# A change to a kernel

A Trainium2 kernel in Tile. Each change is traced through the code before it is run; then its result is given, and at the end why.

## The inputs

The reference program's inputs, by name, type and shape:

~~~text
x: float32 [2708, 128]
adj: float32 [2708, 2708]
L0_gnn_msg_w: float32 [128, 256]
L0_gnn_msg_b: float32 [128]
L0_gnn_upd_w: float32 [128, 256]
L0_gnn_upd_b: float32 [128]
L0_gnn_ln_w: float32 [128]
L0_gnn_ln_b: float32 [128]
L1_gnn_W_msg: float32 [128, 128]
L1_gnn_b_msg: float32 [128]
L1_gnn_W_q: float32 [128, 128]
L1_gnn_W_k: float32 [128, 128]
L1_gnn_gate_bias: float32 []
L1_gnn_W_upd: float32 [256, 128]
L1_gnn_b_upd: float32 [128]
L1_gnn_ln_gamma: float32 [128]
L1_gnn_ln_beta: float32 [128]
L2_gnn_W: float32 [128, 128]
L2_gnn_b: float32 [128]
L2_gnn_att_wl: float32 [128]
L2_gnn_att_wr: float32 [128]
L2_gnn_att_b: float32 [1]
L3_gnn_W: float32 [128, 128]
L3_gnn_b: float32 [128]
~~~

## The kernel

This version passes the check below. Parts that the changes do not touch are left out, as marked.

~~~python
import math
from contextlib import ExitStack
import numpy as np
import concourse.bass as bass
import concourse.tile as tile
from concourse import mybir
from concourse.masks import make_identity
from concourse._compat import with_exitstack
F32 = mybir.dt.float32
BF16 = mybir.dt.bfloat16
U32 = mybir.dt.uint32
AF = mybir.ActivationFunctionType
ALU = mybir.AluOpType
AX = mybir.AxisListType
PSUM = bass.MemoryType.PSUM
P = 128
BANK = 512
# ... lines 18 to 24 left out
def spans(start, stop, step):
    return [(a, min(a + step, stop)) for a in range(start, stop, step)]
@with_exitstack
def gnn_stack(ctx: ExitStack, tc: tile.TileContext, t, out: bass.AP):
    nc = tc.nc
    N, D = t["x"].shape
    assert D == P
    NT = -(-N // P)
    NFULL = N // P
    rows = [min(P, N - i * P) for i in range(NT)]
    adj, adjT = t["adj"], t["adjT"]
    const = ctx.enter_context(tc.tile_pool(name="const", bufs=1))
    keep = ctx.enter_context(tc.tile_pool(name="keep", bufs=1))
    ident = const.tile([P, P], F32, name="ident")
    make_identity(nc, ident)
# ... lines 40 to 56 left out
    if NFULL < NT:
        nc.sync.dma_start(out=x[:rows[-1], NT - 1, :], in_=t["x"][NFULL * P:, :])
    def wide(v, n=D):
        return v[:, :, None].to_broadcast([v.shape[0], v.shape[1], n])
    def over_tiles(r, n=NT, p=P):
        return r[:p, None, :].to_broadcast([p, n, r.shape[1]])
    def groups():
        g = [(a, b, P) for a, b in spans(0, NFULL, BANK // D)]
        if NFULL < NT:
            g.append((NFULL, NT, rows[-1]))
        return g
    class Values:
# ... lines 69 to 78 left out
        def mul(self, a, b):
            return self.tt(a, b, ALU.mult)
# ... lines 81 to 94 left out
        def sqrt(self, a):
            s = self.act(a, AF.Sqrt)
            q = self.mul(a, self.recip(s))
            return self.ts(self.add(s, q), 0.5, ALU.mult)
        def norm(self, sq):
            return self.sqrt(self.ts(sq, TINY * TINY, ALU.max))
        def shrink(self, n):
            return self.ts(self.recip(self.ts(n, TINY, ALU.max)), MAXNORM, ALU.mult, 1.0, ALU.min)
        def artanh_over(self, z):
            zc = self.ts(z, ZMAX, ALU.min)
            q = self.recip(self.ts(zc, -1.0, ALU.mult, 1.0, ALU.add))
            q = self.mul(self.ts(zc, 1.0, ALU.add), q)
            a = self.ts(self.act(q, AF.Ln), 0.5, ALU.mult)
            f = self.mul(a, self.recip(z))
            s = self.mul(z, z)
            p = self.ts(s, 1.0 / 9.0, ALU.mult, 1.0 / 7.0, ALU.add)
# ... lines 111 to 119 left out
    def scaled(dst, src, v):
        nc.vector.tensor_tensor(dst, src, wide(v), op=ALU.mult)
# ... lines 122 to 126 left out
    def normalize(dst, src, st, a, b, V):
        even, odd = st[:, a:b, 1], st[:, a:b, 4]
        d = V.tt(even, odd, ALU.subtract)
        q = V.new(d)
        nc.vector.scalar_tensor_tensor(q, d, 0.25, d, op0=ALU.mult, op1=ALU.mult)
        m = V.tt(st[:, a:b, 2], st[:, a:b, 5], ALU.add)
        nc.vector.scalar_tensor_tensor(q, m, 1.0 / D, q, op0=ALU.mult, op1=ALU.add)
        r = V.recip(V.sqrt(V.ts(q, LN_EPS, ALU.add)))
        mu = V.ts(V.tt(even, odd, ALU.add), 0.5, ALU.mult)
        off = V.new(d)
        nc.vector.scalar_tensor_tensor(off, mu, -1.0, r, op0=ALU.mult, op1=ALU.mult)
        for i in range(a, b):
            c = slice(i - a, i - a + 1)
            if i % 3 == 2:
                nc.scalar.activation(dst[:, i, :], src[:, i, :], AF.Identity, bias=off[:, c], scale=r[:, c])
            else:
                nc.vector.tensor_scalar(dst[:, i, :], src[:, i, :], r[:, c], off[:, c], op0=ALU.mult, op1=ALU.add)
    def resnorm(h, xb, g, st, V):
        st2 = V.pool.tile([P, NT, 6], F32, name=f"{V.tag}_st2")
        for a, b in runs():
            normalize(h, h, st, a, b, V)
            nc.vector.tensor_tensor(h[:, a:b, :], h[:, a:b, :], over_tiles(g, b - a), op=ALU.mult)
# ... lines 149 to 152 left out
    def transposed(dst, src, psum):
        for n, (a, b, r) in enumerate(groups()):
            ps = psum.tile([P, BANK], F32, name="ps")
            for i in range(a, b):
                nc.tensor.transpose(ps[:, (i - a) * P:(i - a) * P + r], src[:r, i, :], ident[:r, :r])
            w = (b - a - 1) * P + r
            (nc.scalar.copy if n % 2 else nc.vector.tensor_copy)(dst[:, a * P:a * P + w], ps[:, :w])
    def linear_T(dst, w, src, psum, bias=None):
        for a, b in spans(0, N, BANK):
            ps = psum.tile([P, BANK], F32, name="ps")
# ... lines 163 to 167 left out
    def sums(dst, a, b, r, terms, psum, bias):
        ps = psum.tile([P, BANK // D, D], F32, name="ps")
        for i in range(a, b):
            for k, (src, w) in enumerate(terms):
                nc.tensor.matmul(ps[:r, i - a, :], src[:, i * P:i * P + r], w,
                                 start=k == 0, stop=k == len(terms) - 1)
        nc.vector.tensor_tensor(dst, ps[:r, :b - a, :], over_tiles(bias, b - a, r), op=ALU.add)
    def linear_rows(dst, terms, psum, bias=None):
        nc.vector.memset(dst[:, NT - 1, :], 0.0)
        for a, b, r in groups():
            ps = psum.tile([P, BANK // D, D], F32, name="ps")
            for i in range(a, b):
                for k, (src, w) in enumerate(terms):
# ... lines 181 to 184 left out
            else:
                nc.vector.tensor_tensor(dst[:r, a:b, :], ps[:r, :b - a, :], over_tiles(bias, b - a, r), op=ALU.add)
    NB = 22
    JB = -(-N // NB)
    NFB = N // JB
    CAP, RG = 5, 25
    NC = P // RG
    LR = NC * RG
    LT = -(-N // LR)
    OV = 16
    EDGE = float(P)
    FP16 = mybir.dt.float16
    D_SCALE, A_SCALE = 2.0 ** 8, 2.0 ** 10
    HALF = P // 2
    HB = 8
    PB = BANK // P
    thirds = spans(0, NB, HB)
    def even(n):
        m = n // 16 * 16
        return [(0, m), (m, n)] if 0 < m < n else [(0, n)]
    with ExitStack() as l0:
        wp = l0.enter_context(tc.tile_pool(name="l0", bufs=1))
        aggT = wp.tile([P, LT * LR], F32, name="aggT")
        msg_s, msg_d = weight("L0_msg_wT", 0), weight("L0_msg_wT", P)
        upd_x, upd_a = weight("L0_upd_wT", 0), weight("L0_upd_wT", P)
        msg_b, msg_br = column("L0_gnn_msg_b"), across("L0_gnn_msg_b")
        upd_b, ln_w, ln_b = across("L0_gnn_upd_b"), across("L0_gnn_ln_w"), across("L0_gnn_ln_b")
        bad_n = wp.tile([1, 1], mybir.dt.int32, name="bad_n")
        with ExitStack() as msg:
            mp = msg.enter_context(tc.tile_pool(name="msg", bufs=1))
            dram = msg.enter_context(tc.tile_pool(name="tables", bufs=1, space=bass.MemoryType.DRAM))
            d_tab = dram.tile([NB * JB, D], F32, name="d_tab")
            s_tab = dram.tile([NT * P, D], F32, name="s_tab")
            sq_tab = dram.tile([2, NT * P, D], FP16, name="sq_tab")
            tri = mp.tile([JB, P], BF16, name="tri")
            one = mp.tile([P, RG], F32, name="one")
            nc.vector.tensor_add(one, ident[:, 0:RG], ident[:, RG:2 * RG])
            for k in range(2, CAP):
                nc.vector.tensor_add(one, one, ident[:, k * RG:(k + 1) * RG])
            same = mp.tile([P, P], FP16, name="same")
            nc.vector.memset(same, 0.0)
            nc.vector.tensor_copy(same[:2 * RG, :CAP * RG].rearrange("p (k i) -> p k i", k=CAP),
                                  one[:2 * RG, None, :].to_broadcast([2 * RG, CAP, RG]))
            nc.vector.tensor_copy(same[HALF:HALF + 2 * RG, :], same[:2 * RG, :])
            own = mp.tile([P, RG], F32, name="own")
            nc.vector.tensor_scalar(own, one, 1.0 / A_SCALE, None, op0=ALU.mult)
            spread = mp.tile([P, NC, 32], F32, name="spread")
            nc.vector.memset(spread, 0.0)
            fold = mp.tile([HALF, 32], F32, name="fold")
            nc.vector.tensor_add(fold, ident[:HALF, :32], ident[:HALF, 32:HALF])
            nc.vector.tensor_copy(spread[:, :, :RG], ident[:, :LR].rearrange("p (c i) -> p c i", c=NC))
            DA = D + RG
            dA = [mp.tile([JB, NB, NC, DA], FP16, name=f"dA{q}") for q in range(2)]
# ... lines 238 to 246 stand in the diff
                    out=trif[:, :JB], in_=trif[:, :JB], compare_op=ALU.is_gt, fill=0.0, base=0,
                    pattern=[[1, JB]], channel_multiplier=-1)
# ... lines 249 to 284 stand in the diff
                nc.gpsimd.memset(v[:, :, :, LR:], 0.0)
            for v in W_all:
                nc.gpsimd.memset(v, 0.0)
            lp = msg.enter_context(tc.tile_pool(name="load", bufs=3))
            ap_ = msg.enter_context(tc.tile_pool(name="rowsof", bufs=3))
            mk = msg.enter_context(tc.tile_pool(name="masks", bufs=2))
            sp = msg.enter_context(tc.tile_pool(name="ranks", bufs=3))
            op_ = msg.enter_context(tc.tile_pool(name="past", bufs=1))
            gp = msg.enter_context(tc.tile_pool(name="fetch", bufs=3))
            vp = msg.enter_context(tc.tile_pool(name="values", bufs=3))
            up = msg.enter_context(tc.tile_pool(name="sums", bufs=2))
            ep = msg.enter_context(tc.tile_pool(name="slots", bufs=5))
            p_misc = msg.enter_context(tc.tile_pool(name="ps_misc", bufs=1, space=PSUM))
            p_slot = msg.enter_context(tc.tile_pool(name="ps_slot", bufs=1, space=PSUM))
            p_out = msg.enter_context(tc.tile_pool(name="ps_out", bufs=1, space=PSUM))
            sl_all = [p_slot.tile([P, 2, BANK], F32, name=f"sl{n}") for n in range(3)]
            for v in sl_all:
# ... lines 302 to 307 stand in the diff
                    self.r = min(P, N - self.r0)
                    self.at, self.mask, self.rk, self.S = ([None for _ in thirds] for _ in range(4))
                    self.ps, self.ar, self.far, self.ix = {}, {}, {}, {}
                def when(self):
                    base = (self.t - 1) * NB
                    yield base + 8, self.load_s
                    for h, (b0, b1) in enumerate(thirds):
                        b = base + b0
                        yield b - 10, lambda h=h: self.load(h)
                        yield b - 1, lambda h=h: self.find(h)
                        at = (1, 3, 5, 7) if b1 - b0 == HB else (1, 2, 4, 5)
                        for n in range(2):
                            m = 2 * h + n
                            yield b + at[n], lambda h=h, n=n: self.rank(h, n)
                            yield b - 5 + 4 * n, lambda m=m: self.load_row(m)
                            yield b + at[2 + n], lambda m=m: self.rank_row(m)
                            yield b + at[2 + n], lambda m=m: self.past(m)
                            yield b + at[2 + n], lambda m=m: self.largest_of(m)
                        yield b + 9, lambda h=h: self.part0(h)
                        yield b + 10, lambda h=h: self.part1(h)
                        for k, wait in enumerate(((12, 13, 14, 15, 16), (8, 8, 9, 11, 11), (14, 15, 16, 17, 18))[h]):
# ... lines 329 to 334 stand in the diff
                        yield b + 2 + n * 9, lambda n=n: self.fetch(n)
# ... lines 336 to 345 stand in the diff
                        src = sq_tab[q, self.r0:self.r0 + LR, :].rearrange("(c i) d -> i c d", c=NC)
                        for k, (a, e) in enumerate(spans(0, NC, 3)):
                            p = k * HALF + q * RG
                            nc.sync.dma_start(out=self.s3[p:p + RG, :e - a, :], in_=src[:, a:e, :])
                def load(self, h):
                    r0, r = self.r0, self.r
                    a = self.at[h] = lp.tile([JB, HB, P], F32, name="at")
                    b0, b1 = thirds[h]
                    full = min(b1, NFB)
                    if r < P:
                        nc.vector.memset(a, 0.0)
                    elif full < b1:
                        nc.vector.memset(a[:, full - b0, :], 0.0)
                    src = adjT[b0 * JB:full * JB, r0:r0 + r].rearrange("(b p) i -> p b i", p=JB)
                    for p0, p1 in even(JB):
                        nc.sync.dma_start(out=a[p0:p1, :full - b0, :r], in_=src[p0:p1])
                    if full < b1:
                        for p0, p1 in even(N - NFB * JB):
                            nc.sync.dma_start(out=a[p0:p1, full - b0, :r],
                                              in_=adjT[NFB * JB + p0:NFB * JB + p1, r0:r0 + r])
                def find(self, h):
                    n = thirds[h][1] - thirds[h][0]
                    self.mask[h] = mk.tile([JB, HB, P], BF16, name="mask")
                    nc.vector.tensor_scalar(self.mask[h][:, :n, :], self.at[h][:, :n, :], 0.0, None,
                                            op0=ALU.not_equal)
                def rank(self, h, n):
                    if n == 0:
                        self.rk[h] = sp.tile([JB, HB, P], BF16, name="rk")
                    b = slice(n * PB, min((n + 1) * PB, thirds[h][1] - thirds[h][0]))
                    ps = p_misc.tile([P, PB, P], F32, name="ps")[:, :b.stop - b.start, :]
                    nc.tensor.matmul(ps, tri, self.mask[h][:, b, :], start=True, stop=True)
                    nc.scalar.copy(self.rk[h][:, b, :], ps[:JB])
                def group_adj(self, h):
                    n = thirds[h][1] - thirds[h][0]
                    return self.at[h][:, :n, :LR].rearrange("p b (c i) -> p b c i", c=NC)
                def part0(self, h):
                    nc.scalar.activation(dA[0][:, thirds[h][0]:thirds[h][1], :, D:], self.group_adj(h), AF.Copy,
                                         scale=A_SCALE)
                def part1(self, h):
                    b = slice(*thirds[h])
                    nc.vector.scalar_tensor_tensor(dA[1][:, b, :, D:], self.group_adj(h), A_SCALE,
                                                   dA[0][:, b, :, D:], op0=ALU.mult, op1=ALU.subtract)
                def slot(self, h, k):
# ... lines 389 to 391 left out
                    nc.vector.tensor_scalar(
                        self.S[h][:, :n, :, k * RG:(k + 1) * RG],
                        self.rk[h][:, :n, :LR].rearrange("p b (c i) -> p b c i", c=NC), EDGE + k, None,
                        op0=ALU.is_equal)
                def load_row(self, m):
                    b1 = min((m + 1) * PB, NB)
                    n_in = min(b1 * JB, N) - m * PB * JB
                    ar = self.ar[m] = ap_.tile([P, PB, JB], F32, name="ar")
                    if self.r < P:
                        nc.vector.memset(ar, 0.0)
                    elif n_in < (b1 - m * PB) * JB:
                        nc.vector.memset(ar.rearrange("p b j -> p (b j)")[:, n_in:(b1 - m * PB) * JB], 0.0)
                    nc.sync.dma_start(out=ar.rearrange("p b j -> p (b j)")[:self.r, :n_in],
                                      in_=adj[self.r0:self.r0 + self.r, m * PB * JB:m * PB * JB + n_in])
                def rank_row(self, m):
                    ps = self.ps[m] = p_misc.tile([P, PB, P], F32, name="ps")
                    for b in range(m * PB, min((m + 1) * PB, NB)):
                        nc.tensor.matmul(ps[:, b % PB, :JB + 1], self.mask[b // HB][:, b % HB, :], tri[:, :JB + 1],
                                         start=True, stop=True)
                def past(self, m):
                    if m == 0:
                        self.o = op_.tile([P, NB, JB], F32, name="o")
                        self.cand = vp.tile([P, NB // 2, 8], F32, name="cand")
                        self.count = vp.tile([P, NB], F32, name="count")
                    b = slice(m * PB, min((m + 1) * PB, NB))
                    n = b.stop - b.start
                    nc.vector.scalar_tensor_tensor(self.o[:, b, :], self.ps[m][:, :n, :JB], EDGE + CAP,
                                                   self.ar[m][:, :n, :], op0=ALU.is_ge, op1=ALU.mult)
                    nc.vector.tensor_scalar(self.count[:, b], self.ps[m][:, :n, JB], -float(CAP), 0.0,
                                            op0=ALU.add, op1=ALU.max)
                def largest_of(self, m):
                    for b in range(m * PB, min((m + 1) * PB, NB), 2):
                        nc.vector.max(self.cand[:, b // 2, :], self.o[:, b:b + 2, :].rearrange("p b j -> p (b j)"))
                def largest(self):
                    c = self.cand.rearrange("p g e -> p (g e)")
                    self.v = vp.tile([P, OV], F32, name="v")
                    for e in range(0, OV, 8):
                        nc.vector.max(self.v[:, e:e + 8], c)
                        if e + 8 < OV:
                            nc.vector.match_replace(c, self.v[:, e:e + 8], c, 0.0)
                def check(self):
                    some = vp.tile([P, OV], F32, name="some")
                    twin = vp.tile([P, OV], F32, name="twin")
                    n = vp.tile([P, 3], F32, name="n")
                    nc.vector.tensor_scalar(some, self.v, 0.0, None, op0=ALU.is_gt)
                    nc.vector.tensor_tensor(twin[:, 1:], self.v[:, 1:], self.v[:, :OV - 1], op=ALU.is_equal)
                    nc.vector.tensor_tensor(twin[:, 1:], twin[:, 1:], some[:, 1:], op=ALU.mult)
# ... lines 439 to 441 left out
                    nc.vector.tensor_tensor(n[:, 2:3], n[:, 2:3], n[:, 0:1], op=ALU.subtract)
                    nc.vector.tensor_tensor(bad[:, self.t:self.t + 1], n[:, 2:3], n[:, 1:2], op=ALU.add)
                def start_far(self, n):
                    g = self.far[n] = gp.tile([P, 8, D], F32, name="far")
                    nc.sync.dma_start(
                        out=g, in_=s_tab[self.r0:self.r0 + P, :][:, None, :].to_broadcast([P, 8, D]))
                def where(self, n):
                    ix = self.ix[n] = gp.tile([P, 8], U32, name="ix")
                    nc.vector.max_index(ix, self.v[:, n * 8:n * 8 + 8], self.o.rearrange("p b j -> p (b j)"))
                def fetch(self, n):
                    for k in range(8):
                        nc.gpsimd.indirect_dma_start(
                            out=self.far[n][:, k, :], out_offset=None, in_=d_tab[:, :],
                            in_offset=bass.IndirectOffsetOnAxis(ap=self.ix[n][:, k:k + 1], axis=0),
                            compute_op=ALU.add)
                def far_gelu(self, n):
                    nc.scalar.activation(self.far[n], self.far[n], AF.Gelu)
                def far_sum(self, k):
                    w, f = self.v[:, k:k + 1], self.far[k // 8][:, k % 8, :]
                    if k == 0:
                        self.extra = up.tile([P, D], F32, name="extra")
                        nc.vector.tensor_scalar(self.extra, f, w, None, op0=ALU.mult)
                    else:
                        nc.vector.scalar_tensor_tensor(self.extra, f, w, self.extra, op0=ALU.mult, op1=ALU.add)
                def turn(self):
                    ps = self.ps_t = p_misc.tile([P, PB, P], F32, name="ps")[:, :2, :].rearrange("p a b -> p (a b)")
                    a = self.agg
                    nc.tensor.matmul(ps[:, :32 * NC], self.extra, spread.rearrange("p c i -> p (c i)"),
                                     start=True, stop=False)
                    nc.tensor.matmul(ps[:, :P], a[:, 0, :], ident, start=False, stop=False)
                    nc.tensor.matmul(ps[:, P:32 * NC], a[:HALF, 1, :], fold, start=False, stop=True)
                def close(self):
                    nc.scalar.copy(aggT[:, self.r0:self.r0 + LR].rearrange("p (c i) -> p c i", c=NC),
                                   self.ps_t[:, :32 * NC].rearrange("p (c i) -> p c i", c=NC)[:, :, :RG])
                def pick(self, b, sl):
                    h, n = divmod(b, HB)
                    group = [sl[:, c // 3, c % 3 * DA:(c % 3 + 1) * DA] for c in range(NC)]
                    for c in range(NC):
                        for q in range(2):
                            nc.tensor.matmul(group[c], self.S[h][:, n, c, :], dA[q][:, b, c, :],
                                             start=c % 3 == 0 and q == 0, stop=False)
                    for k, (a, e) in enumerate(spans(0, NC, 3)):
                        p = slice(k * HALF, k * HALF + 2 * RG)
                        out = sl[:, k, :(e - a) * DA].rearrange("p (c e) -> p c e", c=e - a)[:, :, :D]
                        nc.tensor.matmul(out, same[p], self.s3[p, :e - a, :], start=False, stop=True)
                def add_up(self, pair):
                    if pair[0][0] == 0:
                        self.acc = p_out.tile([P, 2, D], F32, name="acc")
                    jobs = [(b, g, W, c, c * 32, 0) for b, g, _, W in pair for c in range(4)]
                    jobs += [(b, g, W, 4, b % 2 * 32, 1) for b, g, _, W in pair]
                    for b, g, W, c, q, k in jobs:
                        ends = b == NB - 1 and q >= HALF or b >= NB - 2 and k == 1
                        nc.tensor.matmul(self.acc[q:q + 32, k, :], W[:, c, :], g[:, c, :],
                                         start=b == 0 and k == 0, stop=ends)
                    if pair[-1][0] == NB - 1:
                        self.agg = up.tile([P, 2, D], F32, name="agg")
                        for k, m in ((0, P), (1, HALF)):
                            nc.scalar.activation(self.agg[:m, k, :], self.acc[:m, k, :], AF.Copy,
                                                 accum_out=tot[:m, self.t, k:k + 1])
# ... lines 501 to 507 stand in the diff
                    nc.vector.tensor_tensor(
                        W[:, :, :RG].rearrange("p (k c) i -> p k c i", k=2), columns_of(sl, D, DA),
                        own[:, None, None, :].to_broadcast([P, 2, 3, RG]), op=ALU.mult)
                late = []
                for block in range(LT * NB):
                    i, b = divmod(block, NB)
                    while steps and steps[0][0] < block:
                        steps.pop(0)[2]()
                    sl, W = sl_all[block % len(sl_all)], W_all[block % len(W_all)]
                    R[i].pick(b, sl)
                    g = ep.tile([P, 6, D], F32, name="g")
                    nc.scalar.activation(g.rearrange("p (k c) d -> p k c d", k=2), columns_of(sl, 0, D), AF.Gelu,
                                         scale=1.0 / D_SCALE)
                    if late:
                        weigh(*late[-1])
                    while steps and steps[0][0] == block:
                        steps.pop(0)[2]()
                    late.append((b, g, sl, W))
                    if len(late) == LAG + 2:
                        R[(block - LAG) // NB].add_up(late[:2])
                        late = late[2:]
                weigh(*late[-1])
                R[-1].add_up(late)
                for _, _, step in steps:
                    step()
            most = vp.tile([P, 1], F32, name="most")
            ones = vp.tile([P, 1], F32, name="ones")
            fine = vp.tile([P, LT], F32, name="fine")
            nc.vector.memset(ones, 1.0)
            nc.vector.tensor_tensor(fine, tot[:, :, 0], tot[:, :, 1], op=ALU.add)
            nc.vector.tensor_tensor(fine, fine, fine, op=ALU.is_equal)
            nc.vector.tensor_tensor(bad, bad, fine, op=ALU.subtract)
            nc.vector.tensor_scalar(bad, bad, 1.0, None, op0=ALU.add)
            nc.vector.tensor_reduce(most, bad, AX.X, ALU.add)
            ps = p_misc.tile([P, BANK // P, P], F32, name="ps")
# ... lines 543 to 545 left out
        with tc.If(n_bad > 0), ExitStack() as msg:
            mp = msg.enter_context(tc.tile_pool(name="all", bufs=1))
            ap_ = msg.enter_context(tc.tile_pool(name="adjrows", bufs=2))
            gp = msg.enter_context(tc.tile_pool(name="gelu", bufs=3))
            psum = msg.enter_context(tc.tile_pool(name="ps_l0", bufs=2, space=PSUM))
            pbc = msg.enter_context(tc.tile_pool(name="ps_bc", bufs=2, space=PSUM))
            sel = mp.tile([3 * RG, RG], BF16, name="sel")
            nc.vector.tensor_add(sel, ident[:3 * RG, 0:RG], ident[:3 * RG, RG:2 * RG])
            nc.vector.tensor_add(sel, sel, ident[:3 * RG, 2 * RG:3 * RG])
            xT = mp.tile([P, N], F32, name="xT")
            sT = mp.tile([P, N], F32, name="sT")
            dT = mp.tile([P, N], F32, name="dT")
            transposed(xT, x, psum)
            linear_T(sT, msg_s, xT, psum, bias=msg_b)
            linear_T(dT, msg_d, xT, psum)
            HALF_N = -(-N // 2)
            halves = spans(0, N, HALF_N)
            part = mp.tile([P, N, len(halves)], F32, name="part")
            for g0 in range(0, N, RG):
# ... lines 565 to 570 left out
                for n in (2 * RG, RG):
                    nc.gpsimd.tensor_tensor(a[:n, :], a[:n, :], s[:n, :], op=ALU.subtract)
                    nc.gpsimd.tensor_copy(s[:n, :], a[:n, :])
                for i in range(g0, min(g0 + RG, N)):
                    one = sel[:, i - r0:i - r0 + 1].to_broadcast([3 * RG, P])
                    g = gp.tile([P, N], F32, name="g")
                    nc.scalar.activation(g, dT, AF.Gelu, bias=sT[:, i:i + 1])
                    for h, (b0, b1) in enumerate(halves):
                        bc = pbc.tile([P, HALF_N], F32, name="bc")
                        for c0, c1 in spans(b0, b1, BANK):
                            nc.tensor.matmul(bc[:, c0 - b0:c1 - b0], one, s[:, c0:c1], start=True, stop=True)
                        nc.vector.scalar_tensor_tensor(
                            g[:, b0:b1], g[:, b0:b1], 1.0, bc[:, :b1 - b0], op0=ALU.mult, op1=ALU.mult,
                            accum_out=part[:, i, h:h + 1])
            nc.vector.tensor_add(aggT[:, :N], part[:, :, 0], part[:, :, 1])
        xT = l0.enter_context(tc.tile_pool(name="l0x", bufs=1)).tile([P, N], F32, name="xT")
        with tc.tile_pool(name="ps_xT", bufs=4, space=PSUM) as psum:
            transposed(xT, x, psum)
        with ExitStack() as upd:
            rp = upd.enter_context(tc.tile_pool(name="upd", bufs=1))
            psum = upd.enter_context(tc.tile_pool(name="ps_upd", bufs=4, space=PSUM))
# ... lines 592 to 595 left out
            nc.gpsimd.tensor_tensor(xb, x, over_tiles(ln_b), op=ALU.add)
            nc.vector.memset(h[:, NT - 1, :], 0.0)
            for a, b, r in groups():
                g = h[:r, a:b, :]
                sums(g, a, b, r, [(xT, upd_x), (aggT, upd_a)], psum, upd_b)
# ... lines 601 to 604 left out
    with ExitStack() as l1:
        wp = l1.enter_context(tc.tile_pool(name="l1", bufs=1))
        stream = l1.enter_context(tc.tile_pool(name="adj1", bufs=3))
        xT = wp.tile([P, N], F32, name="xT")
        qT = wp.tile([P, N], F32, name="qT")
        mT = wp.tile([P, N], F32, name="mT")
        aggT = wp.tile([P, N], F32, name="aggT")
# ... lines 612 to 615 left out
        msg_bc, msg_br = column("L1_gnn_b_msg"), across("L1_gnn_b_msg")
        gate_b = across("L1_gnn_gate_bias")
        upd_b, gamma, beta = across("L1_gnn_b_upd"), across("L1_gnn_ln_gamma"), across("L1_gnn_ln_beta")
        with ExitStack() as pre:
            psum = pre.enter_context(tc.tile_pool(name="ps_pre1", bufs=2, space=PSUM))
            wT = []
            for w in (w_q, w_k):
                ps = psum.tile([P, BANK], F32, name="ps")
                nc.tensor.transpose(ps[:, :P], w, ident)
                wT.append(wp.tile([P, P], F32, name=f"wT{len(wT)}"))
                nc.vector.tensor_copy(wT[-1], ps[:, :P])
            w_qk = wp.tile([P, P], F32, name="w_qk")
            ps = psum.tile([P, BANK], F32, name="ps")
            nc.tensor.matmul(ps[:, :P], wT[0], wT[1], start=True, stop=True)
            nc.vector.tensor_copy(w_qk, ps[:, :P])
            for a, b, r in groups():
                c = slice(a * P, (b - 1) * P + r)
                n = c.stop - c.start
                ps = psum.tile([P, BANK], F32, name="ps")
                for i in range(a, b):
                    nc.tensor.transpose(ps[:, (i - a) * P:(i - a) * P + r], x[:r, i, :], ident[:r, :r])
                nc.scalar.copy(xT[:, c], ps[:, :n])
                ps = psum.tile([P, BANK], F32, name="ps_m")
                nc.tensor.matmul(ps[:, :n], w_msg, xT[:, c], start=True, stop=True)
                nc.scalar.activation(mT[:, c], ps[:, :n], AF.Identity, bias=msg_bc)
                ps = psum.tile([P, BANK], F32, name="ps_q")
                nc.tensor.matmul(ps[:, :n], w_qk, mT[:, c], start=True, stop=True)
                nc.vector.tensor_copy(qT[:, c], ps[:, :n])
                sums(mrow[:r, a:b, :], a, b, r, [(xT, w_msg)], psum, msg_br)
            nc.gpsimd.tensor_tensor(xb, x, over_tiles(beta), op=ALU.add)
        with ExitStack() as att:
            gp = att.enter_context(tc.tile_pool(name="gates", bufs=2))
            pacc = att.enter_context(tc.tile_pool(name="ps_agg1", bufs=1, space=PSUM))
            plog = att.enter_context(tc.tile_pool(name="ps_log", bufs=2, space=PSUM))
            acc = pacc.tile([P, N], F32, name="acc")
            for j, r in enumerate(rows):
                at = stream.tile([P, N], F32, name="at")
                nc.sync.dma_start(out=at[:r, :], in_=adjT[j * P:j * P + r, :])
                w = gp.tile([P, N], F32, name="w")
                for a, b in spans(0, N, BANK):
                    lg = plog.tile([P, BANK], F32, name="lg")
                    nc.tensor.matmul(lg[:r, :b - a], mT[:, j * P:j * P + r], qT[:, a:b], start=True, stop=True)
                    nc.scalar.activation(w[:r, a:b], lg[:r, :b - a], AF.Sigmoid, bias=gate_b[:r, :],
                                         scale=1.0 / math.sqrt(D))
                nc.vector.tensor_mul(w[:r, :], w[:r, :], at[:r, :])
                nc.vector.tensor_mul(w[:r, :], w[:r, :], at[:r, :])
                for a, b in spans(0, N, BANK):
                    nc.tensor.matmul(acc[:, a:b], mrow[:r, j, :], w[:r, a:b], start=j == 0, stop=j == NT - 1)
            for a, b in spans(0, N, BANK):
                nc.vector.tensor_copy(aggT[:, a:b], acc[:, a:b])
        with ExitStack() as upd:
            rp = upd.enter_context(tc.tile_pool(name="upd1", bufs=1))
            psum = upd.enter_context(tc.tile_pool(name="ps_upd1", bufs=4, space=PSUM))
# ... lines 669 to 672 left out
            for a, b, r in groups():
                g = h[:r, a:b, :]
                sums(g, a, b, r, [(xT, upd_x), (aggT, upd_a)], psum, upd_b)
# ... lines 676 to 679 left out
    with ExitStack() as l2:
        wp = small
        dram = ctx.enter_context(tc.tile_pool(name="l2d", bufs=1, space=bass.MemoryType.DRAM))
# ... lines 683 to 692 left out
        def mobius_add(dst, a, y, sumv, aa, yy, tmp, V):
# ... lines 694 to 696 left out
            ba = V.ts(aa, -1.0, ALU.mult, 1.0, ALU.add)
            by = V.ts(yy, -1.0, ALU.mult, 1.0, ALU.add)
# ... lines 699 to 703 left out
        pairs = l2.enter_context(ExitStack())
# ... lines 705 to 712 left out
        nc.vector.tensor_scalar(off, ident, -1.0, 1.0, op0=ALU.mult, op1=ALU.add)
        with ExitStack() as pre:
            pp = pre.enter_context(tc.tile_pool(name="pre2", bufs=1))
            psum = pre.enter_context(tc.tile_pool(name="ps_pre2", bufs=4, space=PSUM))
            W = Values(pp, "w2_")
            xT = pp.tile([P, N], F32, name="xT")
            h = pp.tile([P, NT, D], F32, name="h")
            u = pp.tile([P, NT, D], F32, name="u")
            tmp = pp.tile([P, NT, D], F32, name="tmp")
            sv = pp.tile([P, NT, D], F32, name="sv")
            yb = pp.tile([P, NT, D], F32, name="yb")
# ... lines 724 to 726 left out
            transposed(xT, x, psum)
# ... lines 728 to 730 left out
            linear_rows(u, [(xT, w_T)], psum)
# ... lines 732 to 738 left out
            bsq = pp.tile([P, D], F32, name="bsq")
# ... lines 740 to 745 left out
            by = pp.tile([P, D], F32, name="by")
            nc.vector.tensor_scalar(by, bias, bk, None, op0=ALU.mult)
            nc.vector.tensor_copy(yb, over_tiles(by))
# ... lines 749 to 752 left out
            nc.vector.tensor_scalar(bv, x2, -1.0, 1.0, op0=ALU.mult, op1=ALU.add)
            rb = W.recip(bv)
            nc.vector.tensor_tensor(X0, W.ts(x2, 1.0, ALU.add), rb, op=ALU.mult)
            scaled(X, h, W.ts(rb, 2.0, ALU.mult))
            f = W.artanh_over(W.norm(x2))
            score = []
            for w in (att_l, att_r):
                nc.vector.tensor_tensor(tmp, h, over_tiles(w), op=ALU.mult)
                score.append(W.mul(f, W.rowsum(tmp)))
            sl = W.ts(score[0], att_b, ALU.add)
            nc.vector.tensor_copy(sr, score[1])
            prod = [pp.tile([P, NT, KP], F32, name=f"prod{k}") for k in range(2)]
            part = pp.tile([P, NT], BF16, name="part")
# ... lines 766 to 768 left out
            for q in range(3):
                nc.vector.tensor_copy(part, rest)
                for n in range(3):
                    nc.vector.tensor_copy(prod[0][:, :, 3 * q + n], part)
                    nc.vector.tensor_scalar(prod[1][:, :, 3 * n + q], part, -1.0, None, op0=ALU.mult)
                rest = W.tt(rest, part, ALU.subtract)
            transposed(XT, X, psum)
            jobs = [(slB, P, lambda i, r: sl[:r, i:i + 1].to_broadcast([r, P]))]
            jobs += [(aux[k], KP, lambda i, r, k=k: prod[k][:r, i, :]) for k in range(2)]
            for dst, m, src in jobs:
                for n, (a, b, r) in enumerate(groups()):
                    ps = psum.tile([P, BANK], F32, name="ps")
                    for i in range(a, b):
                        nc.tensor.transpose(ps[:m, (i - a) * P:(i - a) * P + r], src(i, r), ident[:r, :r])
                    w = (b - a - 1) * P + r
                    (nc.scalar.copy if n % 2 else nc.vector.tensor_copy)(dst[:, a * P:a * P + w], ps[:m, :w])
# ... lines 785 to 787 left out
        assert all(b - a <= 3 * BANK for a, b in halves)
        G = 3
        V0T = wp.tile([P, 2, BANK], F32, name="V0T")
        nc.vector.memset(V0T, 0.0)
        with ExitStack() as att:
# ... lines 793 to 797 left out
            pacc = att.enter_context(tc.tile_pool(name="ps_acc2", bufs=1, space=PSUM))
            pg = att.enter_context(tc.tile_pool(name="ps_g", bufs=4, space=PSUM))
            class Pair:
                acc = {}
                def __init__(self, hf, j):
                    self.hf, self.j, self.r = hf, j, rows[j]
# ... lines 804 to 814 left out
                def gram(self, on_vector):
                    self.m = self.new(pm, "m")
                    for a, b in spans(0, self.w, BANK):
                        ps = pg.tile([P, BANK], F32, name="ps")[:self.r, :b - a]
# ... lines 819 to 821 left out
                        if on_vector:
                            nc.vector.tensor_scalar(self.m[:, a:b], ps, -1.0, 0.0, op0=ALU.mult, op1=ALU.max)
                        else:
                            nc.scalar.activation(self.m[:, a:b], ps, AF.Relu, scale=-1.0)
# ... lines 826 to 831 left out
                def sinh(self):
                    nc.vector.scalar_tensor_tensor(self.u, self.u, LESS_ONE, self.r_, op0=ALU.add, op1=ALU.mult)
# ... lines 834 to 843 left out
                def times_d(self):
                    nc.vector.scalar_tensor_tensor(self.m, self.m, DMAX, self.w_, op0=ALU.min, op1=ALU.mult)
                def over_sinh(self):
                    nc.vector.tensor_mul(self.m, self.m, self.r_)
                def add_up(self):
                    first, last = self.j == 0, self.j == NT - 1
                    if first:
                        Pair.acc = (pacc.tile([P, 3 * BANK], F32, name="accV"),
                                    pacc.tile([P, BANK], F32, name="accO"))
                    accV, accO = Pair.acc
                    pieces = spans(0, self.w, BANK)
                    for a, b in pieces:
                        nc.tensor.matmul(accV[:, a:b], X[:self.r, self.j, :], self.m[:, a:b], start=first, stop=last)
                    for k, (a, b) in enumerate(pieces):
                        nc.tensor.matmul(accO[32 * k:32 * k + 1, :b - a], X0[:self.r, self.j:self.j + 1],
                                         self.m[:, a:b], start=first, stop=last)
                    if last:
                        VT = pr.tile([P, HW], F32, name="r")[:, :self.w]
                        for k, (a, b) in enumerate(pieces):
                            copy = nc.scalar.copy if k % 2 else nc.vector.tensor_copy
                            copy(VT[:, a:b], accV[:, a:b])
                            copy(V0T[32 * k:32 * k + 1, self.hf, :b - a], accO[32 * k:32 * k + 1, :b - a])
# ... lines 866 to 870 left out
            with tc.manual_schedule():
                for v in trio(0):
                    v.load()
                for step in range(-1, len(trios) + 1):
                    now, after, done = trio(step), trio(step + 1), trio(step - 1)
# ... lines 876 to 881 left out
                    if step < 0:
# ... lines 883 to 887 left out
                    if step >= 0:
# ... lines 889 to 909 left out
                    gram(trio(step + 2), 0)
                    for v in now:
                        v.over_sinh()
    HELD = min(NT, 10)
    held = ctx.enter_context(tc.tile_pool(name="adj3", bufs=1))
    kept = {}
    with ExitStack() as fin:
        fp = fin.enter_context(tc.tile_pool(name="fin2", bufs=1))
        V = Values(fp, "v2_")
        psum = fin.enter_context(tc.tile_pool(name="ps_fin2", bufs=3, space=PSUM))
# ... lines 920 to 931 left out
        for a, b, r in groups():
            ps = psum.tile([P, BANK // D, D], F32, name="ps")
            for i in range(a, b):
                nc.tensor.transpose(ps[:r, i - a, :], VT[:, i * P:i * P + r], ident)
            nc.vector.tensor_copy(u[:r, a:b, :], ps[:r, :b - a, :])
        for hf, (c0, c1) in enumerate(halves):
            ps = psum.tile([P, BANK // P, P], F32, name="ps")
            for n in range(BANK // P):
                nc.tensor.transpose(ps[:, n, :], V0T[:, hf, n * P:(n + 1) * P], ident)
            n_t = -(-(c1 - c0) // P)
            for k in range(0, n_t, BANK // P):
                m = min(BANK // P, n_t - k)
# ... lines 944 to 947 left out
        nc.vector.tensor_tensor(tmp, h, u, op=ALU.mult)
        kh = V.tt(V.rowsum(tmp), V0, ALU.subtract)
        scaled(u, u, V.ts(bv, 0.5, ALU.mult))
# ... lines 951 to 972 left out
    with ExitStack() as l3:
        wp = l3.enter_context(tc.tile_pool(name="l3", bufs=1))
        STREAM = 3
        stream = l3.enter_context(tc.tile_pool(name="adj3s", bufs=STREAM))
        pacc = l3.enter_context(tc.tile_pool(name="ps_acc3", bufs=1, space=PSUM))
        psum = l3.enter_context(tc.tile_pool(name="ps_l3", bufs=2, space=PSUM))
# ... lines 979 to 988 left out
        def neighbours(src, order, have):
            acc = pacc.tile([P, N], F32, name="acc")
            for n, j in enumerate(order):
                r = rows[j]
                at = have.get(j)
                if at is None:
                    at = last[j] = stream.tile([P, N], F32, name="at")
                    nc.sync.dma_start(out=at[:r, :], in_=adjT[j * P:j * P + r, :])
                for a, b in spans(0, N, BANK):
                    nc.tensor.matmul(acc[:, a:b], src[:r, j, :], at[:r, a:b], start=n == 0, stop=n == NT - 1)
            return acc
        def swish(acc, then):
            for n, (a, b, r) in enumerate(reversed(groups())):
                c = slice(a * P, (b - 1) * P + r)
                (nc.scalar.copy if n % 2 else nc.vector.tensor_copy)(nT[:, c], acc[:, c])
                g = x1[:r, a:b, :]
                sums(g, a, b, r, [(nT, w3)], psum, b3)
                nc.scalar.activation(gate[:r, a:b, :], g, AF.Sigmoid)
                nc.vector.tensor_tensor(g, g, gate[:r, a:b, :], op=ALU.mult)
                then(a, b)
        far = list(range(HELD, NT))
        last = {}
        acc = neighbours(x, mixed(list(range(HELD)), far), kept)
        swish(acc, lambda a, b: None)
        back = far[::-1]
# ... lines 1014 to 1020 left out
        for a, b in reversed(runs()):
# ... lines 1022 to 1025 left out
            if m < b:
                nc.sync.dma_start(out=out[m * P:, :], in_=x[:rows[-1], m, :])
# ... lines 1028 to 1049 left out
~~~

## The check

Each version is built for the chip and then run in the instruction-level simulator with its race detector on. The run must end, and the outputs must be finite and agree with the reference within bounds. A version can fail by a data race, a semaphore race, a deadlock, NaN or inf, wrong values, a read of memory that it has not written, or a refusal by the build. The simulator fills memory that was never written with NaN and refuses most reads of bytes that still belong to an earlier tile. Tile gives a tile its slot at its first write; tiles of one tag take their slots in the order in which the code first writes them, while other ready work may be reordered; a deadlock over slots is found when the kernel is built.

## Change 1, to the kernel above

~~~diff
--- before.py
+++ after.py
@@ -238,9 +238,7 @@
             bad = mp.tile([P, LT], F32, name="bad")
             tot = mp.tile([P, LT, 2], F32, name="tot")
             nc.gpsimd.memset(tot, 0.0)
-            with ExitStack() as pre:
-                pp = pre.enter_context(tc.tile_pool(name="pre0", bufs=1))
-                psum = pre.enter_context(tc.tile_pool(name="ps_pre0", bufs=4, space=PSUM))
+            with tc.tile_pool(name="pre0", bufs=1) as pp:
                 trif = pp.tile([JB, P], F32, name="trif")
                 nc.vector.memset(trif, 1.0)
                 nc.gpsimd.affine_select(
@@ -249,36 +247,6 @@
                 nc.vector.scalar_tensor_tensor(
                     trif[:, :JB], ident[:JB, :JB], EDGE, trif[:, :JB], op0=ALU.mult, op1=ALU.add)
                 nc.vector.tensor_copy(tri, trif)
-                xT = pp.tile([P, N], F32, name="xT")
-                s = pp.tile([P, NT, D], F32, name="s")
-                d = pp.tile([JB, NB, D], F32, name="d")
-                s_q = [pp.tile([P, NT, D], FP16, name=f"s_q{q}") for q in range(2)]
-                transposed(xT, x, psum)
-                def halves_of(hi, lo, v, scale):
-                    nc.scalar.activation(hi, v, AF.Copy, scale=scale)
-                    nc.vector.scalar_tensor_tensor(lo, v, scale, hi, op0=ALU.mult, op1=ALU.subtract)
-                nc.vector.memset(d[:, NB - 1, :], 0.0)
-                nc.vector.memset(s[:, NT - 1, :], 0.0)
-                blocks = [(a, b, JB) for a, b in spans(0, NFB, BANK // D)]
-                if NFB < NB:
-                    blocks.append((NFB, NB, N - NFB * JB))
-                for n, (a, b, r) in enumerate(blocks):
-                    ps = psum.tile([P, BANK // D, D], F32, name="ps")
-                    for i in range(a, b):
-                        nc.tensor.matmul(ps[:r, i - a, :], xT[:, i * JB:i * JB + r], msg_d, start=True, stop=True)
-                    (nc.scalar.copy if n % 2 else nc.vector.tensor_copy)(d[:r, a:b, :], ps[:r, :b - a, :])
-                    halves_of(dA[0][:, a:b, 0, :D], dA[1][:, a:b, 0, :D], d[:, a:b, :], D_SCALE)
-                    for v in dA:
-                        nc.vector.tensor_copy(v[:, a:b, 1:, :D],
-                                              v[:, a:b, 0:1, :D].to_broadcast([JB, b - a, NC - 1, D]))
-                for p0, p1 in even(JB):
-                    nc.sync.dma_start(out=d_tab.rearrange("(b p) d -> p b d", p=JB)[p0:p1], in_=d[p0:p1])
-                for a, b, r in groups():
-                    sums(s[:r, a:b, :], a, b, r, [(xT, msg_s)], psum, msg_br)
-                    halves_of(s_q[0][:, a:b, :], s_q[1][:, a:b, :], s[:, a:b, :], D_SCALE)
-                for q in range(2):
-                    nc.sync.dma_start(out=sq_tab[q].rearrange("(n p) d -> p n d", p=P), in_=s_q[q])
-                nc.sync.dma_start(out=s_tab.rearrange("(n p) d -> p n d", p=P), in_=s)
             S_all = [mp.tile([JB, HB, NC, P], FP16, name=f"S{n}") for n in range(3)]
             W_all = [mp.tile([P, 6, 32], F32, name=f"W{n}") for n in range(5)]
             for v in S_all:
@@ -302,6 +270,59 @@
                 nc.vector.memset(v, 0.0)
             def columns_of(sl, a, b):
                 return sl[:, :, :3 * DA].rearrange("p k (c e) -> p k c e", c=3)[:, :, :, a:b]
+            xT = aggT
+            def turn_x():
+                for n, (a, b) in enumerate(spans(0, NT, 4)):
+                    ps = sl_all[n // 2][:, n % 2, :]
+                    for i in range(a, b):
+                        r = rows[i]
+                        nc.tensor.transpose(ps[:, (i - a) * P:(i - a) * P + r], x[:r, i, :], ident[:r, :r])
+                    w = min(b * P, N) - a * P
+                    (nc.scalar.copy if n % 2 else nc.vector.tensor_copy)(xT[:, a * P:a * P + w], ps[:, :w])
+            def prepare(n):
+                b0, b1 = 4 * n, min(4 * n + 4, NB)
+                ps = sl_all[n % 3].rearrange("p k (b d) -> p k b d", d=D)
+                d = ep.tile([P, 6, D], F32, name="g")[:JB, :b1 - b0, :]
+                if N < b1 * JB:
+                    nc.vector.memset(d, 0.0)
+                for b in range(b0, b1):
+                    r = min(JB, N - b * JB)
+                    nc.tensor.matmul(ps[:r, 0, b - b0, :], xT[:, b * JB:b * JB + r], msg_d, start=True, stop=True)
+                    if r < JB:
+                        nc.vector.tensor_copy(d[:r, b - b0, :], ps[:r, 0, b - b0, :])
+                full = min(b1, NFB) - b0
+                nc.vector.tensor_copy(d[:, :full, :], ps[:JB, 0, :full, :])
+                hi, lo = (v[:, b0:b1, :, :D] for v in dA)
+                nc.scalar.activation(hi, d[:, :, None, :].to_broadcast([JB, b1 - b0, NC, D]), AF.Copy, scale=D_SCALE)
+                nc.vector.scalar_tensor_tensor(lo[:, :, 0, :], d, D_SCALE, hi[:, :, 0, :], op0=ALU.mult,
+                                               op1=ALU.subtract)
+                nc.gpsimd.tensor_copy(lo[:, :, 1:, :], lo[:, :, 0:1, :].to_broadcast([JB, b1 - b0, NC - 1, D]))
+                rows_of_d = d_tab.rearrange("(b p) d -> p b d", p=JB)
+                for p0, p1 in even(JB):
+                    nc.sync.dma_start(out=rows_of_d[p0:p1, b0:b1, :], in_=d[p0:p1])
+                room = gp.tile([P, 8, D], F32, name="far")
+                a0, a1 = 4 * n, min(4 * n + 4, NT)
+                s = room[:, :a1 - a0, :]
+                if N < a1 * P:
+                    nc.vector.memset(s, 0.0)
+                for a, b, r in groups():
+                    if a0 <= a < a1:
+                        for i in range(a, b):
+                            nc.tensor.matmul(ps[:r, 1, i - a0, :], xT[:, i * P:i * P + r], msg_s, start=True, stop=True)
+                        nc.vector.tensor_tensor(s[:r, a - a0:b - a0, :], ps[:r, 1, a - a0:b - a0, :],
+                                                over_tiles(msg_br, b - a, r), op=ALU.add)
+                parts = room[:, 4:, :].rearrange("p i d -> p (i d)").bitcast(FP16)
+                parts = parts.rearrange("p (q i d) -> p q i d", q=2, d=D)[:, :, :a1 - a0, :]
+                nc.scalar.activation(parts[:, 0], s, AF.Copy, scale=D_SCALE)
+                nc.vector.scalar_tensor_tensor(parts[:, 1], s, D_SCALE, parts[:, 0], op0=ALU.mult, op1=ALU.subtract)
+                for q in range(2):
+                    nc.sync.dma_start(out=sq_tab[q, a0 * P:a1 * P, :].rearrange("(n p) d -> p n d", p=P),
+                                      in_=parts[:, q])
+                nc.sync.dma_start(out=s_tab[a0 * P:a1 * P, :].rearrange("(n p) d -> p n d", p=P), in_=s)
+            def preparation():
+                yield -NB - 9, turn_x
+                for n, b in enumerate((-24, -14, -10, -6, -2, 2)):
+                    yield b, lambda n=n: prepare(n)
             class Rows:
                 def __init__(self, t):
                     self.t, self.r0 = t, t * LR
@@ -329,6 +350,9 @@
                             yield b + wait, lambda h=h, k=k: self.slot(h, k)
                     b = base + NB
                     yield b, self.largest
+                    yield b + 6, self.check
+                    if self.t == 0:
+                        b += 4
                     for n in range(OV // 8):
                         yield b - 1 + n * 9, lambda n=n: self.start_far(n)
                         yield b + 1 + n * 2, lambda n=n: self.where(n)
@@ -336,10 +360,8 @@
                         yield b + 15 + n * 13, lambda n=n: self.far_gelu(n)
                         for k in range(8):
                             yield b + 17 + n * 13 + k // 2, lambda n=n, k=k: self.far_sum(n * 8 + k)
-                    yield b + 6, self.check
-                    b = base + 2 * NB + 14
-                    yield b, self.turn
-                    yield b, self.close
+                    yield b + 36, self.turn
+                    yield b + 36, self.close
                 def load_s(self):
                     self.s3 = up.tile([P, 3, D], FP16, name="s3")
                     for q in range(2):
@@ -501,7 +523,7 @@
             LAG = 3
             assert NC == 5 and NB % 2 == 0
             R = [Rows(i) for i in range(LT)]
-            steps = sorted(((g, n, step) for n, (g, step) in enumerate(x for v in R for x in v.when())),
+            steps = sorted(((g, n, step) for n, (g, step) in enumerate(x for v in [preparation(), *(v.when() for v in R)] for x in v)),
                            key=lambda x: x[:2])
             with tc.manual_schedule():
                 def weigh(b, g, sl, W):
~~~

### Trace

1. Inventory, in diff order.
 - Hunk 1: the `pre0` pool keeps only `trif`; its PSUM pool `ps_pre0` goes.
 - Hunk 2: removes the up-front building of `xT`, `d`, `s`, `s_q`, `dA[..][:D]`, `d_tab`, `s_tab` and `sq_tab`.
 - Hunk 3: adds `turn_x`, `prepare(n)` and `preparation`. They use `aggT` as `xT`, `sl_all` (three tiles of two banks), tag `g` of `ep` (5 slots) and tag `far` of `gp` (3 slots).
 - Hunk 4: `check` moves up, and for `t == 0` `b += 4` delays `start_far`, `where`, `fetch`, `far_gelu` and `far_sum`.
 - Hunk 5: `turn` and `close` go to `b + 36`.
 - Hunk 6: `preparation()` joins the sorted step list, ahead of the rows.

2. Order of steps. Keys are `(g, n)`. In the loop, steps with key below `block` run before `pick`; steps equal to `block` run after the Gelu and after `weigh(*late[-1])`. So `turn_x` (-31) and `prepare(0..4)` (-24, -14, -10, -6, -2) precede block 0, and `prepare(5)` runs inside block 2. Does each reader come later?
 - `load_s` of `t = 0` is at -22 + 8 = -14, behind `prepare(1)`; it reads `sq_tab` rows 0 to 124, written by `prepare(0)`.
 - `pick(20)` and `pick(21)` need `dA` from `prepare(5)` at 2.
 - `fetch(0)` of `t = 0` is at 0 + 4 + 2 = 6, after the last `d_tab` write at 2.
 - `start_far(0)` is at 3 and reads `s_tab` rows 0 to 127.
 Every table read follows its write in the code, and Tile makes the semaphores. This closes.

3. Tails. For `n = 5`, `b0 = 20` and `b1 = 22`. Where `NFB = 21`, `N < b1 * JB` triggers `memset(d, 0.0)`; block 21 is copied with `r` rows and `full = 1` copies block 20. `s` is zeroed likewise when `N < a1 * P`. The `parts` view takes four of the eight rows of `room`: 4 x 128 fp32 is 1024 fp16, which is 2 x 4 x 128. The bytes fit and are written before the DMAs read them.

4. Operands. Transposes write fp32 to PSUM from fp32 input. The only new GpSimd compute is `nc.gpsimd.tensor_copy(lo[:, :, 1:, :], ...)`, from SBUF to SBUF; the Trainium skill's PSUM page bars GpSimd from PSUM only. Each matmul output is 128 columns inside one bank, and each group is a single matmul with start and stop, so clearing written-bits over the bank spoils no open sum. Legal.

5. `aggT` as `xT`. The first `close` for `t = 0` is now at 4 + 36 = 40, after `prepare(5)` at 2. For other `t`, `base + 22 + 36` equals the old `base + 58`. `far_sum(15)` of `t = 0` falls at 4 + 17 + 13 + 3 = 37, before `turn` at 40. This closes.

6. Tag `g`, 5 slots. At block 2, `g0`, `g1`, `g2` are live and `prepare(5)` takes a fourth; `g3` makes five. `g4` needs one more while `add_up` of blocks 0 and 1 comes after it. Everything that uses the tile of `prepare(5)` stands earlier in the code, so its slot can return to the pool. Tag `far`: at block 30 live tiles are `t0 n1` (12 to 37), `t1 n0` (21 to 42) and `t1 n1`: three of three. `t2 n0` starts at 43, after 42. Both counts fit.

7. Do the `sl_all` banks used by `prepare(5)` still hold something? `ps = sl_all[n % 3]` gives `sl_all[2]`, and block 2 also uses `sl_all[2 % 3]`. In block 2 the order is `pick(2)`, Gelu, `weigh` of block 1, then `prepare(5)`. `weigh` of block 2 comes in block 3 and reads `columns_of(sl, D, DA)`, columns 128 to 152 for the first group of each bank. `prepare(5)` writes columns 0 to 255 of bank half 0 (blocks 20 and 21), and up to 255 of half 1. So those adjacency columns, for groups 0 and 3, become `d` and `s` values before `weigh` reads them. Tile orders the accesses as written, so there is no race, only wrong finite weights. This is a fault if the kernel is built.

8. Does the delay of `where` collide with tag `o`, which has one slot (`op_`, `bufs=1`)? `where(n)` reads `self.o`. For `t = 0`, `b = base + NB = 0`, then 4, so `where(0)` is at 5 and `where(1)` at 4 + 1 + 2 = 7. For `t = 1`, `base = 0`, and `thirds[0]` spans 8, so `at = (1, 3, 5, 7)` and `past(0)` is at `b + at[2] = 5`. There `if m == 0` creates a new `o`, and `scalar_tensor_tensor(self.o[:, b, :], ...)` writes it first. The old timing put `where` at 1 and 3, both before 5.

9. Follow that. At block 5 the list runs `where(0)` of `R[0]`, then `past(0)` of `R[1]`. The new `o` needs the sole slot, which is released only after `R[0].o`'s last reader, the `max_index` of `where(1)`, in block 7. Both are VectorE instructions, and the Trainium skill's PSUM page calls the VectorE queue strict FIFO. With the order as written in `tc.manual_schedule()`, `past(0)` waits for a slot which `max_index` behind it must free: a cycle. For a middle case, `t = 1`, `where(1)` is at 25 and `past(0)` of `t = 2` at 27, so only the first turn is affected. Only if the builder moved `where(1)` ahead across blocks would it dissolve; the printed lines do not show how `manual_schedule` treats it.

10. Weighing. The slot cycle over `o` between blocks 5 and 7 is met when the kernel is built, before any number is computed. The overwrite of `sl_all[2]` in block 2 would give wrong values if the build got through. The forecast is a deadlock over the single `o` slot, with wrong values as the second possibility.

Verdict before the run: it deadlocks (chance of passing: 4 in 100).

### Result

The version deadlocked.

~~~text
DeadlockException: Deadlock detected!
Tile o_613 (needed by I-616, InstTensorScalarPtr from kernel.py::440) is waiting for a slot of tag 'o' (without tag= or offset=, a tile's tag is its name) of pool 'past' (bufs=1); all of that tag's slots are held by o_268.
Tile ps_703 (needed by I-704, InstMatmult from kernel.py::431) is waiting for a slot of tag 'ps' (without tag= or offset=, a tile's tag is its name) of pool 'ps_misc' (bufs=1); all of that tag's slots are held by ps_608.
If the tiles on a line above must be live at the same time, raise bufs= for their tag or give some of them another tag.
  line 1068, in kernel: with tile.TileContext(nc) as tc:
~~~

## Trying a fix

Steps 8 and 9 found it: `o_613` is the second `o`, first written by `past(0)` at 5, and `o_268` awaits `where(1)` at 7; `ps_703` waits behind it on `ps_608`. Keep `where` at 1 and 3. Step 7's overwrite of `sl_all[2]` also needs mending.

~~~diff
--- before.py
+++ after.py
@@ -322,5 +322,5 @@
             def preparation():
                 yield -NB - 9, turn_x
-                for n, b in enumerate((-24, -14, -10, -6, -2, 2)):
+                for n, b in enumerate((-24, -14, -10, -6, -2, 1)):
                     yield b, lambda n=n: prepare(n)
             class Rows:
@@ -356,5 +356,5 @@
                     for n in range(OV // 8):
                         yield b - 1 + n * 9, lambda n=n: self.start_far(n)
-                        yield b + 1 + n * 2, lambda n=n: self.where(n)
+                        yield base + NB + 1 + n * 2, lambda n=n: self.where(n)
                         yield b + 2 + n * 9, lambda n=n: self.fetch(n)
                         yield b + 15 + n * 13, lambda n=n: self.far_gelu(n)
~~~

Both `where` calls now precede `past(0)` at 5, and `fetch` still follows the last `d_tab` write. In block 1 `sl_all[2]` is idle until `pick(2)`, so `prepare(5)` there spoils no unread sums. Tag `g` keeps its count of five, `far` its three, and `ix` needs two of three. The space is unchanged. The remaining risk is an unseen fault in views or left-out lines of the new preparation, which the deadlock may have hidden. Chance of passing: 82 in 100.

The patched version passed the check.

The run confirms that the build now orders every step and that the outputs agree, though the patched version was not run on a chip. The patch cures the fault: the last read of the old `o` now precedes the next turn's first write. It gives up the first turn's later `where` and one block of delay for `prepare(5)`. Moving that step follows the code, but no run tested it alone. Raising `bufs` of pool `past` would also free the order, but a second `o` takes 10,912 more bytes a partition, which do not fit in SBUF beside the pools open here.

## Why change 1 failed

The rule is that, with one slot and a fixed order on an engine, the old tile's last use must stand before the new tile's first write when both are on that engine, as here on VectorE; it comes from the code and the message. Before the change `where` fell at 1 and 3, which protected `o`. For step 7's fault the rule is that, once `pick` has filled a tile of `sl_all`, the columns that its block's `weigh` reads may be overwritten only after that `weigh`; any other use of the tile must end before the next `pick` into it.

On a chip. The build stops while the instructions are being ordered, so no program exists and nothing reaches a chip.

The trace in hindsight. Steps 8 and 9 decided it: 5 and 7 against 5, recounted and right. Step 9 left open how `manual_schedule` treats the order; the message settles that `where(1)` was not moved ahead. Step 7's second fault holds in the code but no run reached it: `prepare(5)` uses `sl_all[5 % 3]`, tile 2, inside block 2, while `weigh` of block 2 reads columns 128 to 152 in block 3. The patched version lacks it, since `prepare(5)` now stands in block 1, before `pick(2)` fills tile 2.

To carry over. When a change delays one turn's steps in a fixed order, list for each tag whose slots are all held the last use of the tile that must give up its slot against the first write of the tile that needs it. With one slot, as here, these are the old tile and the next one.
